# ScalarE's share of the adjacency mask: first pass cut into two column halves and moved to an earlier place in the per-tile step

A Trainium2 kernel in raw Bass, reviewed for correctness before it was run.

## The reference

~~~python
import numpy as np
import jax
import jax.numpy as jnp
def _softmax(x, axis=-1):
    return jax.nn.softmax(x, axis=axis)
def _gelu(x):
    return jax.nn.gelu(x, approximate=True)
def _silu(x):
    return jax.nn.silu(x)
def _sigmoid(x):
    return jax.nn.sigmoid(x)
def _layernorm(x, axis=-1, eps=1e-05):
    m = jnp.mean(x, axis=axis, keepdims=True)
    v = jnp.var(x, axis=axis, keepdims=True)
    return (x - m) / jnp.sqrt(v + eps)
def _scatter_add(tgt, idx, src, axis=0):
    return tgt.at[idx].add(src)
def _segment_sum(src, seg, n):
    return jax.ops.segment_sum(src, seg, n)
kernel_name = 'mk_adj_ffn_d1_adj_r2_a2baca'
def setup_inputs(seed: int=0):
    np.random.seed(seed)
    _w = jnp.asarray
    def _rec_inputs():
        import jax
        import jax.numpy as jnp
        _gk = jax.random.key(seed)
        x = -0.0002928 + 1 * jax.random.normal(jax.random.fold_in(_gk, 1), (3327, 256), jnp.float32)
        _a = jax.random.bernoulli(jax.random.fold_in(_gk, 2), 0.00240457, (3327, 3327))
        adj = _a.astype(jnp.int32)
        return (x, adj)
    x, adj = _rec_inputs()
    def _L0_gnn_setup():
        import jax, jax.numpy as jnp
        import numpy as np
        N, D_IN, D_OUT = (4096, 256, 256)
        key = jax.random.key(seed)
        ks = jax.random.split(key, 8)
        scale_in = 1.0 / np.sqrt(D_IN)
        scale_cat = 1.0 / np.sqrt(2 * D_OUT)
        return {'x': jax.random.normal(ks[0], (N, D_IN), dtype=jnp.float32), 'adj': jax.random.randint(ks[1], (N, N), 0, 2, dtype=jnp.int32), 'W_self': jax.random.uniform(ks[2], (D_IN, D_OUT), jnp.float32, -scale_in, scale_in), 'b_self': jax.random.uniform(ks[3], (D_OUT,), jnp.float32, -scale_in, scale_in), 'W_nb': jax.random.uniform(ks[4], (D_IN, D_OUT), jnp.float32, -scale_in, scale_in), 'b_nb': jax.random.uniform(ks[5], (D_OUT,), jnp.float32, -scale_in, scale_in), 'W_comb': jax.random.uniform(ks[6], (2 * D_OUT, D_OUT), jnp.float32, -scale_cat, scale_cat), 'b_comb': jax.random.uniform(ks[7], (D_OUT,), jnp.float32, -scale_cat, scale_cat)}
    _L0_gnn_all = _L0_gnn_setup()
    _L0_gnn_in = {k: v for k, v in _L0_gnn_all.items() if k in ('W_self', 'b_self', 'W_nb', 'b_nb', 'W_comb', 'b_comb')}
    del _L0_gnn_all
    def _L0_ffn_setup():
        import jax, jax.numpy as jnp
        import numpy as np
        N_DIM = 256
        HEADS = 8
        NUM_EXPERTS = 32768
        NUM_KEYS = 128
        DIM_KEY = 128
        TOPK = 16
        SCALE = 0.02
        key = jax.random.key(seed)
        k0, k1, k2, k3, k4 = jax.random.split(key, 5)
        x = jax.random.normal(k0, (1, 1024, N_DIM), dtype=jnp.float32)
        W_q = jax.random.normal(k1, (N_DIM, 2 * HEADS * DIM_KEY), dtype=jnp.float32) * SCALE
        keys = jax.random.normal(k2, (HEADS, NUM_KEYS, 2, DIM_KEY), dtype=jnp.float32) * SCALE
        down_embed = jax.random.normal(k3, (NUM_EXPERTS, N_DIM), dtype=jnp.float32) * SCALE
        up_embed = jax.random.normal(k4, (NUM_EXPERTS, N_DIM), dtype=jnp.float32) * SCALE
        return {'x': x, 'W_q': W_q, 'keys': keys, 'down_embed': down_embed, 'up_embed': up_embed}
    _L0_ffn_all = _L0_ffn_setup()
    _L0_ffn_in = {k: v for k, v in _L0_ffn_all.items() if k in ('W_q', 'keys', 'down_embed', 'up_embed')}
    del _L0_ffn_all
    return {'x': x, 'adj': adj, 'L0_gnn_W_self': _L0_gnn_in['W_self'], 'L0_gnn_b_self': _L0_gnn_in['b_self'], 'L0_gnn_W_nb': _L0_gnn_in['W_nb'], 'L0_gnn_b_nb': _L0_gnn_in['b_nb'], 'L0_gnn_W_comb': _L0_gnn_in['W_comb'], 'L0_gnn_b_comb': _L0_gnn_in['b_comb'], 'L0_ffn_W_q': _L0_ffn_in['W_q'], 'L0_ffn_keys': _L0_ffn_in['keys'], 'L0_ffn_down_embed': _L0_ffn_in['down_embed'], 'L0_ffn_up_embed': _L0_ffn_in['up_embed']}
def reference(x, adj, L0_gnn_W_self, L0_gnn_b_self, L0_gnn_W_nb, L0_gnn_b_nb, L0_gnn_W_comb, L0_gnn_b_comb, L0_ffn_W_q, L0_ffn_keys, L0_ffn_down_embed, L0_ffn_up_embed):
    import jax
    import jax.numpy as jnp
    def _L0_gnn_ref(x, adj, W_self, b_self, W_nb, b_nb, W_comb, b_comb):
        import jax, jax.numpy as jnp
        import numpy as np
        N, D_IN, D_OUT = (4096, 256, 256)
        mask = (adj > 0).astype(x.dtype)
        deg = jnp.sum(mask, axis=1, keepdims=True)
        agg = mask @ x / jnp.maximum(deg, 1.0)
        self_f = x @ W_self + b_self
        nb_f = agg @ W_nb + b_nb
        combined = jnp.concatenate([self_f, nb_f], axis=-1)
        out = combined @ W_comb + b_comb
        return jax.nn.relu(out)
    def _L0_ffn_ref(x, W_q, keys, down_embed, up_embed):
        import jax, jax.numpy as jnp
        import numpy as np
        N_DIM = 256
        HEADS = 8
        NUM_EXPERTS = 32768
        NUM_KEYS = 128
        DIM_KEY = 128
        TOPK = 16
        SCALE = 0.02
        b, n, d = x.shape
        q = (x @ W_q).reshape(b, n, 2, HEADS, DIM_KEY).transpose(2, 0, 1, 3, 4)
        sim = jnp.einsum('pbnhd,hkpd->pbnhk', q, keys)
        sx, ix = jax.lax.top_k(sim[0], TOPK)
        sy, iy = jax.lax.top_k(sim[1], TOPK)
        all_scores = (sx[..., :, None] + sy[..., None, :]).reshape(b, n, HEADS, TOPK * TOPK)
        scores, pk_idx = jax.lax.top_k(all_scores, TOPK)
        w_down = down_embed[pk_idx]
        w_up = up_embed[pk_idx]
        h = jnp.einsum('bnd,bnhkd->bnhk', x, w_down)
        h = jax.nn.gelu(h, approximate=False)
        h = jax.nn.softmax(scores, axis=-1) * h
        return jnp.einsum('bnhk,bnhkd->bnd', h, w_up)
    x = x + _L0_gnn_ref(_layernorm(x, axis=-1), adj, L0_gnn_W_self, L0_gnn_b_self, L0_gnn_W_nb, L0_gnn_b_nb, L0_gnn_W_comb, L0_gnn_b_comb)
    x = x + _L0_ffn_ref(_layernorm(x, axis=-1)[None], L0_ffn_W_q, L0_ffn_keys, L0_ffn_down_embed, L0_ffn_up_embed)[0]
    return x
_drawn_inputs = setup_inputs
def setup_inputs(seed=0):
    import zlib
    import numpy as np
    out = dict(_drawn_inputs(seed))
    spreads = {}
    factors = {'L0_gnn_b_self': 6.226,
     'L0_gnn_b_nb': 5.268,
     'L0_gnn_b_comb': 3.171,
     'L0_ffn_W_q': 8.0,
     'L0_ffn_keys': 8.0,
     'L0_ffn_down_embed': 8.0,
     'L0_ffn_up_embed': 8.0}
    for name, (base, spread) in spreads.items():
        noise = np.random.default_rng([zlib.crc32(name.encode()), seed]).standard_normal(out[name].shape)
        drawn = base * np.exp(spread * noise) if base else spread * noise
        out[name] = jnp.asarray(drawn.astype(out[name].dtype))
    for name, factor in factors.items():
        out[name] = (out[name] * factor).astype(out[name].dtype)
    return out
~~~

## The kernel before

This version passed the check below.

Parts that the change does not touch are left out, as marked.

~~~python
from contextlib import ExitStack
import numpy as np
import concourse.bass as bass
from concourse import mybir
from concourse.alu_op_type import AluOpType as ALU
ACT = mybir.ActivationFunctionType
AX = mybir.AxisListType
F32, F16, BF16, I32 = mybir.dt.float32, mybir.dt.float16, mybir.dt.bfloat16, mybir.dt.int32
P = 128
D = 256
KD = D // P
HEADS, KEYS, TOPK = 8, 128, 16
EPS = 1e-5
TINY = 1e-30
UP = 2048.0
TAKEN = -(2.0 ** 127)
RECTS = [(0, 1, 16), (1, 1, 8), (2, 2, 5), (4, 4, 3), (8, 8, 1)]
SLOTS = [(i0 + a) * TOPK + b for i0, ni, nj in RECTS for a in range(ni) for b in range(nj)]
S = len(SLOTS)
assert all(i * TOPK + j in SLOTS for i in range(TOPK) for j in range(TOPK) if (i + 1) * (j + 1) <= TOPK)
def graph_and_experts(nc, x, adj_t, wself_t, wnb_t, wcomb, bcols, bcomb, wq_t, keys_t, down_t, up, out):
    N = x.shape[0]
    T = (N + P - 1) // P
    LAST = N - (T - 1) * P
    CA = 20
    PH = 2 * HEADS
    assert T % 2 == 0
    GROUPS = [(T * g // 4, T * (g + 1) // 4) for g in range(4)]
    with ExitStack() as ctx:
        def sb(name, shape, dt=F32):
            return ctx.enter_context(nc.sbuf_tensor(name, shape, dt))
        def psum(name, shape, dt=F32):
            return ctx.enter_context(nc.psum_tensor(name, shape, dt))
        def sem(name):
            return ctx.enter_context(nc.semaphore(name))
# ... lines 36 to 63 left out
        shift_x = sb("shift_x", [P, T])
        raw = sb("raw", [P, 2, T, P], I32)
        inv = sb("inv", [P, CA, P], BF16)
        mask = sb("mask", [P, 2, T, P], F16)
        deg1 = sb("deg1", [P, 2])
# ... lines 69 to 130 left out
        max_step, max_turned, max_spread, scale_step, hi_split, lo_split = (
            sem("max_step"), sem("max_turned"), sem("max_spread"), sem("scale_step"), sem("hi_split"),
            sem("lo_split"))
        raw_loaded, xs_loaded, x_loaded, stored = (
            [sem(f"{n}_{e}") for e in ("even", "odd")] for n in ("raw_loaded", "xs_loaded", "x_loaded", "stored"))
        inv_ready, mask_act, mask_rest = sem("inv_ready"), sem("mask_act"), sem("mask_rest")
        agg_done, deg_step, rdeg_ready, aggn_ready = sem("agg_done"), sem("deg_step"), sem("rdeg_ready"), sem("aggn_ready")
        tp_done, lhs_ready, ob_done, r1_ready, x1_ready = (
# ... lines 139 to 156 left out
        def tiles_loop(eng, first, last, offsets, step):
# ... lines 158 to 164 left out
            for i in range(lo_i + 2 * n2, last + 1):
                step(i, i % 2, lambda off, i=i: 0 <= i + off < T)
        def loads(t, b):
            return 8 * (t - b) + 16
        def at_least(eng, s, value):
            if type(value) is not int or value > 0:
                eng.wait_ge(s, value)
        block = ctx.enter_context(nc.Block())
        @block.sync
        def _(sp):
# ... lines 175 to 193 left out
            def load_raw(t, b):
                at_least(sp, mask_act, t - 1)
                at_least(sp, mask_rest, t - 1)
                sp.dma_start(raw[:, b], adj_t[bass.ds(t, 1)].rearrange("o p c i -> (o p) c i")).then_inc(raw_loaded[b], 16)
            def load_cur(t, b):
                if type(t) is int and t == 0:
                    for ready in xs_ready:
                        sp.wait_ge(ready, 1)
                at_least(sp, tp_done, t - 1)
                at_least(sp, x1_ready, t - 1)
                sp.dma_start(xs_cur[:, b], xs[:, bass.ds(t, 1), :].rearrange("p o d -> p (o d)")).then_inc(xs_loaded[b], 16)
                rows = LAST if type(t) is int and t == T - 1 else P
                sp.dma_start(x_cur[0:rows, b], x[bass.ds(t * P, rows), :]).then_inc(x_loaded[b], 16)
            def store(t, b):
                sp.wait_ge(out_ready, t + 1)
                rows = LAST if type(t) is int and t == T - 1 else P
                sp.dma_start(out[bass.ds(t * P, rows), :], out_sb[0:rows, b]).then_inc(stored[b], 16)
            def step(i, b, live):
                if live(5):
                    load_raw(i + 5, 1 - b)
                if live(3) and not (type(i) is int and i == -3):
                    load_cur(i + 3, 1 - b)
                if live(-3):
                    store(i - 3, 1 - b)
            load_x(0)
            load_x(1)
            load_small()
            load_x(2)
            load_x(3)
            load_raw(0, 0)
            sp.dma_start(wq_in, wq_t).then_inc(fold_in, 16)
            sp.dma_start(keys_in, keys_t).then_inc(fold_in, 16)
            load_cur(0, 0)
            load_raw(1, 1)
            sp.dma_start(down_sb[:], down_t.rearrange("(c p) s -> p c s", p=P)).then_inc(expert_in, 16)
            sp.dma_start(up_sb[:], up).then_inc(expert_in, 16)
            spread_bias()
            tiles_loop(sp, -3, T + 2, (-3, 5), step)
            for b in range(2):
                sp.wait_ge(stored[b], 8 * T)
        @block.gpsimd
        def _(pool):
            pool.memset(ident[:], 0.0).then_inc(filled, 1)
            pool.memset(neg_half[:], -0.5).then_inc(filled, 1)
            pool.memset(eps[:], EPS).then_inc(filled, 1)
            pool.memset(up_rows[:], UP).then_inc(filled, 1)
            pool.memset(hi[:, :, D:D + 2], 1.0).then_inc(filled, 1)
            pool.memset(x_cur[:], 0.0).then_inc(filled, 1)
            pool.memset(ones_row, 1.0).then_inc(filled, 1)
            pool.wait_ge(filled, 7)
            pool.affine_select(out=ident[:], in_=ident[:], compare_op=ALU.not_equal, fill=1.0, base=0,
                               pattern=[[-1, P]], channel_multiplier=1).then_inc(ident_ready, 1)
            def rstd_of_x(g):
                r = slice(*GROUPS[g])
                pool.wait_ge(stats_x, GROUPS[g][1])
                pool.tensor_scalar(rs0[:, r], mv[:, r, 1], EPS, UP ** -2, ALU.add, ALU.mult).then_inc(rstd_x, 1)
                pool.wait_ge(rstd_x, 4 * g + 1)
                pool.tensor_tensor(rs1[:, r], rs0[:, r], neg_half[:, r], ALU.pow).then_inc(rstd_x, 1)
                pool.wait_ge(rstd_x, 4 * g + 2)
                pool.tensor_tensor(rs0[:, r], mv[:, r, 0], rs1[:, r], ALU.mult).then_inc(rstd_x, 1)
                pool.wait_ge(rstd_x, 4 * g + 3)
                pool.tensor_scalar(shift_x[:, r], rs0[:, r], -1.0, None, ALU.mult).then_inc(rstd_x, 1)
            def low_of_x(g):
                r = slice(*GROUPS[g])
                pool.wait_ge(hi_ready[g], 1)
                pool.tensor_tensor(lo[:, r], xs[:, r], hi[:, r, 0:D], ALU.subtract).then_inc(lo_ready[g], 1)
            def pairs(t, b):
                wait_apart(pool, ranked, 4 * t + 4, apart_pool)
                slot = 0
                for i0, ni, nj in RECTS:
                    o = cand[:, b, :, slot:slot + ni * nj].rearrange("p h (i j) -> p h i j", j=nj)
                    sx = s16[:, b, 0, :, i0:i0 + ni].rearrange("p h (i o) -> p h i o", o=1)
                    sy = s16[:, b, 1, :, 0:nj].rearrange("p h (o j) -> p h o j", o=1)
                    last = pool.tensor_tensor(o, sx.to_broadcast([P, HEADS, ni, nj]),
                                              sy.to_broadcast([P, HEADS, ni, nj]), ALU.add)
                    slot += ni * nj
                last.then_inc(cand_ready, 1)
            def fall(t, b):
                at_least(pool, e1_ready, t)
                wait_apart(pool, cand_ready, t + 1, apart_pool)
                pool.tensor_tensor(below[:], cand[:, b], cand[:, b, :, 0:1].to_broadcast([P, HEADS, S]),
                                   ALU.subtract).then_inc(below_ready, 1)
            def fall_top(t):
                at_least(pool, e16_ready, t)
                wait_apart(pool, top_ready, t + 1, apart_pool)
                pool.tensor_tensor(drop[:], top[:], top[:, :, 0:1].to_broadcast([P, HEADS, TOPK]),
                                   ALU.subtract).then_inc(drop_ready, 1)
            def weigh(t):
                pool.wait_ge(e1_ready, t + 1)
                wait_apart(pool, taken_ready, t + 1, apart_pool)
                pool.tensor_tensor(sel[:], e1[:], taken[:], ALU.mult).then_inc(pool_step, 1)
            def normalise_weights(t):
                wait_apart(pool, pool_step, 5 * t + 1, apart_pool)
                wait_apart(pool, zrec_ready, t + 1, apart_pool)
                pool.tensor_tensor(prob[:], sel[:],
                                   zrec[:].rearrange("p (h o) -> p h o", o=1).to_broadcast([P, HEADS, S]),
                                   ALU.mult).then_inc(pool_step, 1)
            def sum_heads(t):
                def chain(n):
                    wait_apart(pool, pool_step, 5 * t + n, apart_pool)
                chain(2)
                pool.tensor_tensor(half4, prob[:, 0:4], prob[:, 4:8], ALU.add).then_inc(pool_step, 1)
                chain(3)
                pool.tensor_tensor(half2, half4[:, 0:2], half4[:, 2:4], ALU.add).then_inc(pool_step, 1)
                chain(4)
                pool.tensor_tensor(coef[:], half2[:, 0], half2[:, 1], ALU.add).then_inc(pool_step, 1)
                chain(5)
            def scale_by_gelu(t, b):
                at_least(pool, wt_done, t)
                wait_apart(pool, gelu_ready, t + 2 - b, apart_pool)
                pool.tensor_tensor(w[:], coef[:], gelu_all[:, bass.ds(t, 1), :].rearrange("p o s -> p (o s)"),
                                   ALU.mult).then_inc(w_ready, 1)
            def residual(t, b):
                wait_apart(pool, r1_ready, t + 1, apart_pool)
                wait_apart(pool, x_loaded[b], loads(t, b), apart_pool)
                pool.tensor_tensor(x1[:, bass.ds(t, 1), :].rearrange("p o d -> p (o d)"), r1[:], x_cur[:, b],
                                   ALU.add).then_inc(x1_ready, 1)
            def rstd_of(t):
                at_least(pool, x2_ready, t)
                wait_apart(pool, mv_ready, t + 1, apart_pool)
                pool.tensor_scalar(veps[:], mvb[:, 1:2], EPS, UP ** -2, ALU.add, ALU.mult).then_inc(veps_step, 1)
                wait_apart(pool, veps_step, 2 * t + 1, apart_pool)
                pool.tensor_tensor(rstd[:], veps[:], neg_half[:, 0:1], ALU.pow).then_inc(veps_step, 1)
                wait_apart(pool, veps_step, 2 * t + 2, apart_pool)
                pool.tensor_scalar(shift[:], mvb[:, 0:1], rstd[:], -1.0, ALU.mult, ALU.mult).then_inc(rstd_ready, 1)
            def low_of_x2t(t):
                pool.wait_ge(x2hi_ready, t + 1)
                wait_apart(pool, x2t_ready, t + 1, apart_pool)
                pool.tensor_tensor(x2t_lo[:], x2t[:], x2t_hi[:], ALU.subtract).then_inc(x2lo_ready, 1)
            def finish(t, b):
                if type(t) is not int or t > 1:
                    pool.wait_ge(stored[b], loads(t, b) - 16)
                wait_apart(pool, up_kept, t + 1, apart_pool)
                pool.tensor_tensor(out_sb[:, b], up_keep[:], x1[:, bass.ds(t, 1), :].rearrange("p o d -> p (o d)"),
                                   ALU.add).then_inc(out_ready, 1)
            def mask_part(t, b):
                wait_apart(pool, raw_loaded[b], loads(t, b), apart_pool)
                if type(t) is not int or t > 1:
                    wait_apart(pool, agg_done, t - 1, apart_pool)
                pool.tensor_scalar(mask[:, b, CA:T], raw[:, b, CA:T], 1.0, 0.0, ALU.min,
                                   ALU.max).then_inc(mask_rest, 1)
            def step(i, b, live):
                if live(-1):
                    fall_top(i - 1)
                if live(4):
                    mask_part(i + 4, b)
                if live(0):
                    pairs(i, b)
                if live(-1):
                    weigh(i - 1)
                if live(0):
                    fall(i, b)
                if live(2):
                    residual(i + 2, b)
                if live(-1):
                    normalise_weights(i - 1)
                if live(2):
                    rstd_of(i + 2)
                if live(-1):
                    sum_heads(i - 1)
                    scale_by_gelu(i - 1, 1 - b)
                if live(2):
                    low_of_x2t(i + 2)
                if live(-2):
                    finish(i - 2, b)
            rstd_of_x(0)
            rstd_of_x(1)
            low_of_x(0)
            rstd_of_x(2)
            rstd_of_x(3)
            low_of_x(2)
            residual(0, 0)
            rstd_of(0)
            low_of_x2t(0)
            pool.wait_ge(mask_rest, 3)
            tiles_loop(pool, -1, T + 1, (-2, 4), step)
        @block.scalar
        def _(act):
            def keep_wab():
                act.wait_ge(folded, 1)
                act.copy(wab[:, 0:2], tp_ps[:].rearrange("p (a b) k -> p a (b k)", a=2)).then_inc(fold_kept, 1)
                act.wait_ge(folded, 2)
                act.copy(wab[:, 2:4], tp2_ps[:].rearrange("p (a d) -> p a d", a=2)).then_inc(fold_kept, 1)
            def keep_wsim(n):
                act.wait_ge(folded, 4 + n)
                act.copy(wsim[:, n % 2, (n // 2) * 512:(n // 2 + 1) * 512],
                         sim_ps[n % 2][:].rearrange("p a k -> p (a k)")).then_inc(fold_kept, 1)
            def high_of_wsim(g):
                if g == 0:
                    act.wait_ge(scale_step, 2)
                act.activation(wsim_hi[:, :, g * 512:(g + 1) * 512], wsim[:, :, g * 512:(g + 1) * 512], ACT.Copy,
                               scale=wsim_scale[:, 1:2]).then_inc(hi_split, 1)
            def normalise_x(g):
                t0, t1 = GROUPS[g]
                act.wait_ge(rstd_x, 4 * g + 4)
                for t in range(t0, t1):
                    last = act.activation(xs[:, t], xs[:, t], ACT.Identity, bias=shift_x[:, t:t + 1], scale=rs1[:, t:t + 1])
                last.then_inc(xs_ready[g], 1)
            def high_of_x(g):
                r = slice(*GROUPS[g])
                act.wait_ge(xs_ready[g], 1)
                act.copy(hi[:, r, 0:D], xs[:, r]).then_inc(hi_ready[g], 1)
            def mask_inv(t, b):
                act.wait_ge(raw_loaded[b], loads(t, b))
                at_least(act, mask_act, t)
                act.activation(inv[:], raw[:, b, 0:CA], ACT.Relu, bias=1.0, scale=-1.0).then_inc(inv_ready, 1)
            def mask_of(t, b):
                act.wait_ge(inv_ready, t - 2)
                at_least(act, agg_done, t - 1)
                act.activation(mask[:, b, 0:CA], inv[:], ACT.Relu, bias=1.0, scale=-1.0).then_inc(mask_act, 1)
            def mean(t, b):
                act.wait_ge(rdeg_ready, t + 1)
                act.activation(aggn[:], agg_ps[b][:, 0:D], ACT.Copy, scale=rdeg[:, b:b + 1]).then_inc(aggn_ready, 1)
            def keep_lhs(t):
                act.wait_ge(tp_done, t + 1)
                act.copy(lhs4[:], tp_ps[:]).then_inc(lhs_ready, 1)
            def relu(t):
                act.wait_ge(ob_done, t + 1)
                at_least(act, x1_ready, t)
                act.activation(r1[:], ob_ps, ACT.Relu, scale=1.0 / UP).then_inc(r1_ready, 1)
            def normalise(t):
                at_least(act, tp2_done, t)
                wait_apart(act, rstd_ready, t + 1, apart_act)
                act.activation(x2[:], x1[:, bass.ds(t, 1), :].rearrange("p o d -> p (o d)"), ACT.Identity,
                               bias=shift[:], scale=rstd[:]).then_inc(x2_ready, 1)
            def keep_x2t(t):
                act.wait_ge(tp2_done, t + 1)
                act.copy(x2t_hi[:].rearrange("p k n -> p (k n)"), tp2_ps[:, 0:D]).then_inc(x2hi_ready, 1)
                act.copy(x2t[:].rearrange("p k n -> p (k n)"), tp2_ps[:, 0:D]).then_inc(x2t_ready, 1)
            def keep_sim(t, b, g):
                act.wait_ge(sim_done, 4 * t + g + 1)
                at_least(act, ranked, 4 * t - 4)
                act.activation(sim_sb[:, b, 4 * g:4 * g + 4], sim_ps[g % 2][:], ACT.Copy,
                               scale=wsim_scale[:, 2:3]).then_inc(sim_ready, 1)
            def keep_h(t, b):
                if b == 0:
                    at_least(act, gelu_ready, t)
                act.wait_ge(h_done, t + 1)
                act.activation(hpair[:, b], h_ps, ACT.Copy, scale=1.0 / UP).then_inc(h_ready, 1)
            def gelu_two(t):
                wait_apart(act, h_ready, t + 2, apart_act)
                act.activation(gelu_all[:, bass.ds(t, 2), :], hpair[:], ACT.Gelu).then_inc(gelu_ready, 2)
            def exp(t):
                act.wait_ge(below_ready, t + 1)
                at_least(act, pool_step, 5 * t - 4)
                act.activation(e1[:], below[:], ACT.Exp).then_inc(e1_ready, 1)
            def exp_top(t):
                act.wait_ge(drop_ready, t + 1)
                at_least(act, z_step, t)
                act.activation(e16[:], drop[:], ACT.Exp).then_inc(e16_ready, 1)
            def mark(t):
                act.wait_ge(top_ready, t + 1)
                at_least(act, pool_step, 5 * t - 4)
                act.activation(taken[:], rem2[:], ACT.Relu, bias=minus_one[:], scale=2.0 / TAKEN).then_inc(taken_ready, 1)
            def keep_up(t):
                act.wait_ge(up_done, t + 1)
                at_least(act, out_ready, t)
                act.copy(up_keep[:], up_ps[:, 0:D]).then_inc(up_kept, 1)
            def keep_wt(t):
                act.wait_ge(wt_done, t + 1)
                act.copy(wt[:], wt_ps).then_inc(wt_ready, 1)
            def step(i, b, live):
                if live(-1):
                    exp_top(i - 1)
                    exp(i - 1)
                if live(1):
                    keep_sim(i + 1, 1 - b, 0)
                if live(2) and not (type(i) is int and i == -1):
                    mean(i + 2, b)
                if live(-1):
                    mark(i - 1)
                if live(1):
                    keep_sim(i + 1, 1 - b, 1)
                if live(-2):
                    keep_wt(i - 2)
                if live(2):
                    keep_lhs(i + 2)
                if live(1):
                    keep_sim(i + 1, 1 - b, 2)
                if live(2):
                    relu(i + 2)
                if live(1):
                    keep_sim(i + 1, 1 - b, 3)
                if b and live(0):
                    gelu_two(i - 1)
                if live(1):
                    keep_h(i + 1, 1 - b)
                if live(-2):
                    keep_up(i - 2)
                if live(4):
                    mask_inv(i + 4, b)
                if live(2):
                    normalise(i + 2)
                    keep_x2t(i + 2)
                if live(4):
                    mask_of(i + 4, b)
            high_of_x(0)
            normalise_x(1)
            high_of_x(1)
            keep_wab()
            high_of_x(2)
            normalise_x(3)
            high_of_x(3)
            mean(0, 0)
            keep_wsim(0)
            keep_wsim(1)
            keep_lhs(0)
            keep_wsim(2)
            keep_wsim(3)
            relu(0)
            for n in range(4, PH // 2):
                keep_wsim(n)
            normalise(0)
            keep_x2t(0)
            for g in range(4):
                high_of_wsim(g)
                if g == 1:
                    mean(1, 1)
            tiles_loop(act, -1, T + 1, (-2, 4), step)
        @block.vector
        def _(dve):
            dve.memset(xs[:, T - 1, :], 0.0).then_inc(zeroed, 1)
            dve.memset(minus_one[:], -1.0).then_inc(zeroed, 1)
            def mask_whole(t, b):
                dve.wait_ge(raw_loaded[b], loads(t, b))
                if t > 1:
                    dve.wait_ge(agg_done, t - 1)
                dve.tensor_scalar(mask[:, b, 0:CA], raw[:, b, 0:CA], 1.0, 0.0, ALU.min, ALU.max).then_inc(mask_act, 1)
                dve.tensor_scalar(mask[:, b, CA:T], raw[:, b, CA:T], 1.0, 0.0, ALU.min, ALU.max).then_inc(mask_rest, 1)
            def stats_of_x(g):
                t0, t1 = GROUPS[g]
                dve.wait_ge(x_in[g], 32 if t1 == T else 16)
                for t in range(t0, t1):
                    dve.bn_stats(st6[:, t], xs[:, t]).then_inc(stat_steps, 1)
                for t in range(t0, t1):
                    dve.wait_ge(stat_steps, t + 1)
                    dve.bn_aggr(mv[:, t], st6[:, t]).then_inc(stats_x, 1)
            def normalise_x(g):
                t0, t1 = GROUPS[g]
                dve.wait_ge(rstd_x, 4 * g + 2)
                for t in range(t0, t1):
                    last = dve.tensor_scalar(xs[:, t], xs[:, t], mv[:, t, 0:1], rs1[:, t:t + 1], ALU.subtract, ALU.mult)
                last.then_inc(xs_ready[g], 1)
            def low_of_x(g):
                r = slice(*GROUPS[g])
                dve.wait_ge(hi_ready[g], 1)
                dve.tensor_tensor(lo[:, r], xs[:, r], hi[:, r, 0:D], ALU.subtract).then_inc(lo_ready[g], 1)
            stats_of_x(0)
            stats_of_x(1)
            normalise_x(0)
            stats_of_x(2)
            stats_of_x(3)
            normalise_x(2)
            mask_whole(0, 0)
            low_of_x(1)
            low_of_x(3)
            dve.wait_ge(folded, 3)
            dve.wait_ge(small_in, 80)
            dve.tensor_tensor(cvec[:, 0], up_ps[0:1, 0:D], bc_in, ALU.add).then_inc(cvec_ready, 1)
            for n in range(3):
                dve.wait_ge(cvec_ready, 2 * n + 1)
                dve.tensor_copy(cpart[:, n], cvec[:, n]).then_inc(cvec_ready, 1)
                if n < 2:
                    dve.wait_ge(cvec_ready, 2 * n + 2)
                    dve.tensor_tensor(cvec[:, n + 1], cvec[:, n], cpart[:, n], ALU.subtract).then_inc(cvec_ready, 1)
            def largest(n):
                dve.wait_ge(fold_kept, 3 + n)
                dve.tensor_reduce(max8[:, n:n + 1], wsim[:, n % 2, (n // 2) * 512:(n // 2 + 1) * 512], AX.X, ALU.max,
                                  apply_absolute_value=True).then_inc(max_step, 1)
            def scale_wsim():
                dve.wait_ge(max_step, 8)
                dve.tensor_reduce(max1[:], max8[:], AX.X, ALU.max).then_inc(max_step, 1)
                mask_whole(2, 0)
                dve.wait_ge(max_turned, 1)
                dve.tensor_reduce(max0[:], up_ps[0:1, 0:P], AX.X, ALU.max).then_inc(max_step, 1)
                dve.wait_ge(max_spread, 1)
                dve.tensor_scalar(wsim_scale[:, 0:1], up_ps[:, P:P + 1], TINY, 2.0 ** -15, ALU.max,
                                  ALU.mult).then_inc(scale_step, 1)
                dve.wait_ge(scale_step, 1)
                dve.reciprocal(wsim_scale[:, 1:2], wsim_scale[:, 0:1]).then_inc(scale_step, 1)
                dve.tensor_scalar(wsim_scale[:, 2:3], wsim_scale[:, 0:1], 1.0 / UP, None, ALU.mult).then_inc(scale_step, 1)
            def low_of_wsim(g):
                dve.wait_ge(scale_step, 3)
                dve.wait_ge(hi_split, g + 1)
                dve.scalar_tensor_tensor(out=wsim_lo[:, :, g * 512:(g + 1) * 512],
                                         in0=wsim[:, :, g * 512:(g + 1) * 512], scalar=wsim_scale[:, 1:2],
                                         in1=wsim_hi[:, :, g * 512:(g + 1) * 512], op0=ALU.mult,
                                         op1=ALU.subtract).then_inc(lo_split, 1)
            def count_neighbours(t, b):
                dve.wait_ge(agg_done, t + 1)
                dve.tensor_scalar(deg1[:, b:b + 1], agg_ps[b][:, D:D + 1], 1.0, None, ALU.max).then_inc(deg_step, 1)
            def one_over_count(t, b):
                dve.wait_ge(deg_step, t + 1)
                dve.reciprocal(rdeg[:, b:b + 1], deg1[:, b:b + 1]).then_inc(rdeg_ready, 1)
            count = [0, 0]
            def signal(ins, b):
                count[b] += 1
                ins.then_inc(steps[b], 1)
                return count[b]
            def rank(t, b, sb_, g, *others):
                others = list(others) + [None] * 3
                wait_apart(dve, sim_ready, 4 * t + g + 1, apart_dve)
                if type(t) is not int or t > 1:
                    wait_apart(dve, cand_ready, t - 1, apart_dve)
                rows = range(4 * g, 4 * g + 4)
                best = [s16[:, b, q // HEADS, q % HEADS] for q in rows]
                done = [signal(dve.max(best[k][:, 0:8], sim_sb[:, b, q]), sb_) for k, q in enumerate(rows)]
                if others[0]:
                    others[0]()
                for k, q in enumerate(rows):
                    dve.wait_ge(steps[sb_], done[k])
                    done[k] = signal(dve.match_replace(rest[:, k], best[k][:, 0:8], sim_sb[:, b, q], TAKEN), sb_)
                if others[1]:
                    others[1]()
                for k in range(4):
                    dve.wait_ge(steps[sb_], done[k])
                    last = dve.max(best[k][:, 8:16], rest[:, k])
                    if k < 3:
                        signal(last, sb_)
                last.then_inc(ranked, 1)
                if others[2]:
                    others[2]()
            def take(t, b, sb_, h0, other=None):
                hs = range(h0, h0 + 4)
                if h0 == 0:
                    wait_apart(dve, cand_ready, t + 1, apart_dve)
                    if type(t) is not int or t > 0:
                        wait_apart(dve, drop_ready, t, apart_dve)
                        wait_apart(dve, taken_ready, t, apart_dve)
                n = {h: signal(dve.max(top[:, h, 0:8], cand[:, b, h]), sb_) for h in hs}
                if other:
                    other()
                for h in hs:
                    dve.wait_ge(steps[sb_], n[h])
                    n[h] = signal(dve.match_replace(rem1[:, h], top[:, h, 0:8], cand[:, b, h], TAKEN), sb_)
                for h in hs:
                    dve.wait_ge(steps[sb_], n[h])
                    n[h] = signal(dve.max(top[:, h, 8:16], rem1[:, h]), sb_)
                for h in hs:
                    dve.wait_ge(steps[sb_], n[h])
                    last = dve.match_replace(rem2[:, h], top[:, h, 8:16], rem1[:, h], TAKEN)
                    if h < HEADS - 1:
                        signal(last, sb_)
                if h0 + 4 == HEADS:
                    last.then_inc(top_ready, 1)
            def sum_top(t):
                dve.wait_ge(e16_ready, t + 1)
                dve.tensor_reduce(zsum[:], e16[:], AX.X, ALU.add).then_inc(z_step, 1)
            def one_over_sum(t):
                at_least(dve, pool_step, 5 * t - 3)
                dve.wait_ge(z_step, t + 1)
                dve.reciprocal(zrec[:], zsum[:]).then_inc(zrec_ready, 1)
            def stats(t):
                wait_apart(dve, x1_ready, t + 1, apart_dve)
                dve.bn_stats(st6b[:], x1[:, bass.ds(t, 1), :].rearrange("p o d -> p (o d)")).then_inc(st_step, 1)
            def mean_and_variance(t):
                wait_apart(dve, st_step, t + 1, apart_dve)
                dve.bn_aggr(mvb[:], st6b[:]).then_inc(mv_ready, 1)
            def step(i, b, live):
                if count[1 - b]:
                    dve.wait_ge(steps[1 - b], count[1 - b])
                    dve.sem_clear(steps[1 - b])
                count[1 - b] = 0
                count[b] = 0
                if live(1):
                    rank(i + 1, 1 - b, b, 0)
                    if live(-1):
                        rank(i + 1, 1 - b, b, 1, lambda: sum_top(i - 1), lambda: one_over_sum(i - 1))
                    else:
                        rank(i + 1, 1 - b, b, 1)
                elif live(-1):
                    sum_top(i - 1)
                    one_over_sum(i - 1)
                if live(2):
                    stats(i + 2)
                if live(0):
                    take(i, b, b, 0, (lambda: mean_and_variance(i + 2)) if live(2) else None)
                elif live(2):
                    mean_and_variance(i + 2)
                if live(1):
                    rank(i + 1, 1 - b, b, 2)
                if live(0):
                    take(i, b, b, 4)
                if live(1):
                    rank(i + 1, 1 - b, b, 3)
                if live(3):
# ... lines 680 to 699 left out
        def _(pe):
# ... lines 701 to 721 left out
            def aggregate(t, b, c0, c1):
                if c0 == 0:
                    pe.wait_ge(mask_act, t + 1)
                    pe.wait_ge(mask_rest, t + 1)
                    at_least(pe, aggn_ready, t - 1)
                for c in range(c0, c1):
                    if type(t) is int and t == 0:
# ... lines 729 to 739 left out
            def turn(t, b):
                pe.wait_ge(aggn_ready, t + 1)
                pe.wait_ge(xs_loaded[b], loads(t, b))
                at_least(pe, lhs_ready, t)
                for k in range(KD):
                    pe.transpose(tp_ps[:, k], aggn[:, k * P:(k + 1) * P], ident[:])
# ... lines 746 to 748 left out
            def combine(t):
                pe.wait_ge(lhs_ready, t + 1)
                at_least(pe, r1_ready, t)
                pe.matmul(ob_ps, up_rows[:], cbias[:], start=True, stop=False)
                for q in range(4):
                    mm = pe.matmul(ob_ps, lhs4[:, q], wab[:, q], start=False, stop=(q == 3))
                mm.then_inc(ob_done, 1)
            def turn_x2(t):
                pe.wait_ge(x2_ready, t + 1)
                at_least(pe, h_ready, t)
                for k in range(KD):
                    mm = pe.transpose(tp2_ps[:, k * P:(k + 1) * P], x2[:, k * P:(k + 1) * P], ident[:])
                mm.then_inc(tp2_done, 1)
            def similar(t, gs=range(4)):
                if 0 in gs:
                    wait_apart(pe, x2lo_ready, t + 1, apart_pe)
                for g in gs:
                    if type(t) is int and t == 0:
                        pe.wait_ge(lo_split, g + 1)
                    at_least(pe, sim_ready, 4 * t + g - 1)
                    for k in range(KD):
                        for lhs, rhs in ((x2t_hi, wsim_hi), (x2t_hi, wsim_lo), (x2t_lo, wsim_hi)):
# ... lines 771 to 779 left out
            def turn_w(t):
                at_least(pe, up_kept, t)
                wait_apart(pe, w_ready, t + 1, apart_pe)
                pe.transpose(wt_ps, w[:], ident[:]).then_inc(wt_done, 1)
# ... lines 784 to 831 left out
def kernel(x, adj, L0_gnn_W_self, L0_gnn_b_self, L0_gnn_W_nb, L0_gnn_b_nb, L0_gnn_W_comb, L0_gnn_b_comb,
# ... lines 833 to 862 left out
    for name, a in given.items():
        a = _np.ascontiguousarray(a)
        arrays[f"in_{name}"] = a
        args.append(nc.dram_tensor(f"in_{name}", a.shape, _mybir.dt.from_np(a.dtype), kind="ExternalInput").ap())
    out = nc.dram_tensor("out_x", (n, D), _mybir.dt.float32, kind="ExternalOutput").ap()
# ... lines 868 to 871 left out
~~~

## The change

ScalarE builds its columns of the neighbour mask in two passes: `inv = relu(1 - adj)`, then `mask = relu(1 - inv)`. The change cuts the first pass into two halves of ten column blocks and issues them around `relu(i + 2)`, in the middle of the step where ScalarE would otherwise wait for TensorE. Each half raises `inv_ready`, so the second pass now waits for two increments per tile. The aim is to fill idle gaps and shorten the tail of the step without changing any value.

~~~diff
--- before.py
+++ after.py
@@ -392,14 +392,16 @@
             def high_of_x(g):
                 r = slice(*GROUPS[g])
                 act.wait_ge(xs_ready[g], 1)
                 act.copy(hi[:, r, 0:D], xs[:, r]).then_inc(hi_ready[g], 1)
-            def mask_inv(t, b):
-                act.wait_ge(raw_loaded[b], loads(t, b))
-                at_least(act, mask_act, t)
-                act.activation(inv[:], raw[:, b, 0:CA], ACT.Relu, bias=1.0, scale=-1.0).then_inc(inv_ready, 1)
+            def mask_inv(t, b, part):
+                if part == 0:
+                    act.wait_ge(raw_loaded[b], loads(t, b))
+                    at_least(act, mask_act, t)
+                r = slice(part * CA // 2, (part + 1) * CA // 2)
+                act.activation(inv[:, r], raw[:, b, r], ACT.Relu, bias=1.0, scale=-1.0).then_inc(inv_ready, 1)
             def mask_of(t, b):
-                act.wait_ge(inv_ready, t - 2)
+                act.wait_ge(inv_ready, 2 * t - 4)
                 at_least(act, agg_done, t - 1)
                 act.activation(mask[:, b, 0:CA], inv[:], ACT.Relu, bias=1.0, scale=-1.0).then_inc(mask_act, 1)
             def mean(t, b):
                 act.wait_ge(rdeg_ready, t + 1)
@@ -469,20 +471,22 @@
                 if live(2):
                     keep_lhs(i + 2)
                 if live(1):
                     keep_sim(i + 1, 1 - b, 2)
+                if live(4):
+                    mask_inv(i + 4, b, 0)
                 if live(2):
                     relu(i + 2)
+                if live(4):
+                    mask_inv(i + 4, b, 1)
                 if live(1):
                     keep_sim(i + 1, 1 - b, 3)
                 if b and live(0):
                     gelu_two(i - 1)
                 if live(1):
                     keep_h(i + 1, 1 - b)
                 if live(-2):
                     keep_up(i - 2)
-                if live(4):
-                    mask_inv(i + 4, b)
                 if live(2):
                     normalise(i + 2)
                     keep_x2t(i + 2)
                 if live(4):
~~~

## The check

The check is the build for the chip, then a run in the instruction-level simulator with its race detector on. The run must end, and the outputs must be finite and agree with the reference within bounds. The ways it can end:

A. it passes
B. a data race: two accesses to the same memory (SBUF, PSUM or DRAM) that nothing orders, a PSUM bank conflict among them
C. a semaphore race: a wait that different increments can meet, or an increment or clear that is not ordered with a wait and can change what the wait sees
D. deadlock or hang: instructions wait on each other for ever, whether the build finds the cycle, the simulator stops, or the run times out
E. NaN or inf turns up in an output or on the way
F. wrong values: finite, but they differ from the reference by more than the check allows
G. a read of memory that was never written or still holds another tile's data, or an access out of bounds
H. the build refuses the kernel: no space, an operand or instruction that the hardware rules do not allow, or a check of the builder such as low-precision accumulation
I. the chip stops the program with an error

## The review, before the run

**Counts on `inv_ready`.** VectorE's `mask_whole` makes tiles 0 to 2. ScalarE's first call is at i = -1, so t = 3, and i + 4 < T stops it at t = 25 (N = 3327, T = 26). Each tile now gives two increments, so after tile t the total is 2(t - 2) = 2t - 4. `act.wait_ge(inv_ready, 2 * t - 4)` asks for 2 at t = 3, 4 at t = 4 and 46 at t = 25. Each value is the full total at that point, so one half alone cannot satisfy it. All increments come from one engine in program order. No other wait on this semaphore is visible.

**Slices.** `part * CA // 2` with CA = 20 gives 0:10 and 10:20. The two halves cover `inv` exactly and match `raw[:, b, r]` in shape [128, 10, 128]. `mask_of` still reads all of `inv` and finds every element written.

**Reuse of `inv` (one buffer).** The first half of tile t overwrites what `mask_of(t - 1)` reads. `at_least(act, mask_act, t)` waits for that pass to complete. Part 1 has no wait of its own, but it follows part 0 in ScalarE's stream, behind the same waits. The only instruction between them is `relu`, which does not touch `inv` or `raw`.

**Reuse of `raw`.** The load of t waits for `mask_act` and `mask_rest` at t - 1. `mask_act` at t - 1 means `mask_of(t - 2)` finished. That pass had waited for both halves of its own tile, so both reads of `raw[:, b]` are over. `loads(t, b)` is right for i + 4, which has the parity of i: t = 3, b = 1 gives 32, the second load into that slot.

**Reuse of `mask`.** `mask_of` keeps its place and its `agg_done` wait at t - 1, so aggregate(t - 2) has finished reading the slot.

**Deadlock from the earlier wait.** This deserves the most work. ScalarE step i now blocks on raw(i + 4) before `relu(i + 2)`, the fourth `keep_sim`, `keep_h` and `keep_up`.
- The sync queue issues that load first in its step i - 1. It needs `mask_of(i + 2)` (ScalarE step i - 2) and `mask_part(i + 2)` (Pool step i - 2).
- Ahead of it in the queue are `load_cur(i + 1)`, which needs turn(i - 1) and residual(i - 1), and `store(i - 5)`, which needs `finish(i - 5)` from Pool step i - 3.
- None of these needs anything from ScalarE step i, and `mask_act` at i + 4 comes from ScalarE's own previous step.

At i = -1, `load_raw(3)` precedes `load_cur(1)` and needs only masks 0 and 1. `mean(1, 1)` in the prologue already needed mask 1. `high_of_wsim(0)` waits for `scale_step`, which VectorE raises after `mask_whole(2, 0)`. So mask counts 2 and 3 do not depend on the moved code. No cycle.

**Lost ordering.** Moving waits earlier only adds knowledge for later instructions. The instructions that used to precede `mask_inv` (`relu`, the fourth `keep_sim`, `gelu_two`, `keep_h`, `keep_up`) supplied nothing it needs. The moved work touches no PSUM, so bank order is as before.

**Numerics.** The functions, scale, bias and dtypes are the same, and adjacency values of 0 and 1 are exact in bf16.

**Build.** A slice object used as an index already appears in `hi[:, r, 0:D]`. `2 * t - 4` has the form of `5 * t - 4` and `4 * t - 4`. It adds one new register-valued expression per step on ScalarE. The loop helper and `wait_apart` are not shown, so register pressure cannot be ruled out fully, but nothing points to it.

Least trusted place: the moved `raw_loaded` wait in front of `relu`, together with the unseen loop helper. The first closes by the trace above.

Chances: A 93%, B 1.5%, C 1%, D 2%, E 0.3%, F 0.5%, G 0.4%, H 1.2%, I 0.1%.

Forecast: A

## The result

The version passed the check.

## Which parts matter

Each of these was run through the same check:

- the change without its part at lines 473 to 475 (from `if live(2):`) of the kernel before: deadlocked ("DeadlockException: Deadlock detected! / simulate(): machine quiescent with 5 timeline(s) still parked — deadlock: /   core 0 I-1160: parked on SemWait { wait: SyncWait { sync_type: semaphore, id: 143, ant_name: Some("inv_ready"), wait_mode: sem_ge_imm, wait_value: Some(2), wait_reg: None }, receive_overhead_ns: 4 }")

## Why

**The wait counts what the step produces.** With N = 3327 there are 26 tiles. ScalarE's loop starts at i = -1, so its first split tile is t = 3.

Each half ends in `.then_inc(inv_ready, 1)`, so after tile t the total is 2(t - 2). `act.wait_ge(inv_ready, 2 * t - 4)` asks for exactly that: 2 at t = 3, 4 at t = 4, 46 at t = 25. Only the two halves together can satisfy it.

**The run with a part left out confirms this dependency.** That run lacks the change's insertion at lines 473 to 475, while the old `mask_inv(i + 4, b)` call stays removed. In code order, the `mask_inv` calls stand in the middle of ScalarE's step and `mask_of(i + 4, b)` comes last. The waiter is `mask_of`, and its producers are the earlier calls in the same stream.

The tool reports a park on `inv_ready` with `wait_value: Some(2)`. The value 2 t - 4 = 2 gives t = 3, the step at i = -1. The increments are missing, so the wait never ends. Whether that run lacked both calls or only one, the semaphore stays below 2. The other parked timelines are not shown.

**`inv` is a single buffer.** Part 0 of tile t overwrites columns that `mask_of(t - 1)` reads. `at_least(act, mask_act, t)` orders the two. Part 1 has no wait of its own and relies on following part 0 in ScalarE's stream. Swapping the halves, or putting the waits under `part == 1`, would leave the first of the two passes without the `raw_loaded` and `mask_act` waits (not run).

**`raw` slots.** `load_raw(t, b)` waits for `mask_act` and `mask_rest` at t - 1, so from t = 5 on `mask_of(t - 2)` has finished. That pass waited for both halves of its tile, so both reads of the slot are over. The wait on `mask_act` therefore protects `raw`.

With the old `t - 2`, the wait at t = 3 would be met by one half, and at t = 4 it would already be met by tile 3. The `inv_ready` wait would then no longer order `mask_of` after the second half. `keep_x2t`, which stands between them, waits for TensorE's transpose of the output of `normalise`, an activation issued after the second half, so whether a race would be reported is open (not run).

**The slices.** `part * CA // 2` and `(part + 1) * CA // 2` give 0:10 and 10:20 with CA = 20. Every column that `mask_of` reads is written, with the same scale, bias and dtypes as before.

**The earlier block on the load.** ScalarE step i now waits for raw tile i + 4 before `relu(i + 2)`. The sync queue issues that load in its step i - 1. The load needs masks up to i + 2, and ScalarE's part of the last one is finished in its step i - 2.

Ahead of it in the queue stand `load_cur(i + 1)`, which needs `residual(i - 1)` and TensorE's `turn(i - 1)`, and `store(i - 5)`, which needs `finish(i - 5)`. On ScalarE's side these rest on `mean(i - 1)`, `relu(i - 1)` and `keep_up(i - 5)`, all in step i - 3. The printed dependencies lead back to earlier ScalarE steps and close no cycle.

**Not settled.** TensorE's step order and most of the loop helper are left out, so the absence of a cycle through them rests on the passing run. The `t - 2` wait, a split without the move and a move without the split were not run. No timing is shown, so the benefit is unknown.

## On a chip

A pass here does not show whether the new place is faster on a chip: by the code, a late load of `raw` now holds up `relu`, the last `keep_sim`, `keep_h` and `keep_up` as well. The Trainium skill's page "DMA: Bandwidth & Descriptors" gives HBM access latency as 0.2 µs on average and 2 µs at high load, so how often that wait bites is left to a chip run.

## The review in hindsight

The forecast was right. The deciding step was the count: "after tile t the total is 2(t - 2) = 2t - 4", checked at t = 3, 4 and 25 against `act.wait_ge(inv_ready, 2 * t - 4)`. The run with the insertion left out parks at exactly the value that the review computed for t = 3.

The second useful step was to follow `mask_act` into the reload of `raw`: "`mask_act` at t - 1 means `mask_of(t - 2)` finished". This links a semaphore on one buffer to the safety of another.

The deadlock trace took the moved wait back through the sync queue to earlier ScalarE steps, and the pass agrees. Its flat "None of these needs anything from ScalarE step i" also depends on TensorE's step order, which is not printed. The review named the loop helper and `wait_apart` as unseen, but not that order.

## What to carry to other kernels

When one instruction is split into several that each raise the same semaphore, recompute every wait on it as increments per trip times trips, and check the first and last trip with real numbers. Follow the consumer's own signal onward too, because it may be what releases the source buffer for its next load. When a producer moves, confirm that it is still issued before its waiter in the same engine's stream: with the insertion left out, the waiter parked for ever. When a wait moves earlier, trace the awaited load back through its queue to see that it needs nothing issued after the wait.
